# A change to a kernel

A Trainium2 kernel in Tile for eight cores. Each change is traced through the code before it is run; then its result is given, and at the end why.

## The inputs

From the reference program:

~~~python
kernel_name = 'mk_early_fusion_d1_tok_img1024_r4_8d2848'
~~~

The reference program's inputs, by name, type and shape, before any split over the cores:

~~~text
x: bfloat16 [16, 3, 96, 96]
txt: bfloat16 [16, 128, 256]
L0_tok_W: bfloat16 [768, 256]
L0_tok_b: bfloat16 [256]
L0_tok_cls_token: bfloat16 [1, 1, 256]
L0_attn_W_qkv: bfloat16 [768, 256]
L0_attn_W_o: bfloat16 [256, 256]
L0_ffn_router_w: bfloat16 [256, 8]
L0_ffn_w1: bfloat16 [8, 256, 1024]
L0_ffn_b1: bfloat16 [8, 1024]
L0_ffn_w2: bfloat16 [8, 1024, 256]
L0_ffn_b2: bfloat16 [8, 256]
L0_ffn_gamma: bfloat16 [8, 256]
L0_ffn_beta: bfloat16 [8, 256]
~~~

## The kernel

This version passes the check below.

~~~python
import numpy as np
import ml_dtypes
import concourse.bass as bass
import concourse.tile as tile
from concourse import mybir
from concourse.libnrt import PhysicalAddress, get_fabric
from concourse.replica_groups import logical_to_physical_core_id
BF = mybir.dt.bfloat16
F32 = mybir.dt.float32
U32 = mybir.dt.uint32
ALU = mybir.AluOpType
ACTF = mybir.ActivationFunctionType
AX = mybir.AxisListType
D = 256
NT = 357
H = 16
NEG = -1.0e30
E = 8
C = 128
def input_shard_spec():
    ax = ("core_b", "core_a", "hbm")
    return {"x": (ax, None, None, None), "txt": (ax, None, None)}
def _tables():
    bf = ml_dtypes.bfloat16
    ident = np.eye(128)
    upper = np.triu(np.ones((128, 128)), 1)
    ones = np.ones((128, 128))
    iota1 = np.tile(np.arange(1, 129)[None, :], (128, 1))
    p = np.arange(128)
    negt = np.where(p[:, None] > p[None, :], NEG, 0.0)
    negi = np.where((p[:, None] % 64) > np.arange(64)[None, :], NEG, 0.0)
    ind = np.zeros((128, 128))
    for b in range(2):
        ind[0, 64 * b + 1 : 64 * b + 37] = 1
        ind[1, 64 * b] = 1
    pos = np.zeros(NT)
    for b in range(2):
        pos[b * 128 : (b + 1) * 128] = 37 + np.arange(128)
        pos[256 + 64 * b : 256 + 64 * b + 37] = np.arange(37)
    dd = p % 16
    freq = 10000.0 ** ((dd // 2 * 2) / 16.0)
    ang = pos[None, :] / freq[:, None]
    sgn = np.where(dd % 2 == 0, -1.0, 1.0)[:, None]
    cosT = np.cos(ang)
    sinT = np.sin(ang) * sgn
    blob0 = np.concatenate([ident, ind], axis=1).astype(bf)
    iota2 = np.repeat(iota1, 2, axis=1)
    blob = np.concatenate([cosT, sinT, negt, negi, upper, ones, iota2], axis=1).astype(bf)
    iota8 = np.tile(np.arange(8)[None, None, :], (128, 3, 1)).astype(np.float64)
    for r in list(range(37, 64)) + list(range(101, 128)):
        iota8[r, 2, :] = -1
    pm = np.stack([((p // 16) % 2 == 0), ((p // 16) % 2 == 1)], axis=1).astype(np.float64)
    f32 = np.concatenate([pm, iota8.reshape(128, 24), ident], axis=1).astype(np.float32)
    return blob0, blob, f32
def kernel(tc, ins, outs):
    nc = tc.nc
    out = outs[0]
    blob0_np, blob_np, f32_np = _tables()
    blob0_d = nc.inline_tensor(blob0_np, name="cblob0")
    blob_d = nc.inline_tensor(blob_np, name="cblob")
    f32_d = nc.inline_tensor(f32_np, name="cf32")
    def after(later, earlier):
        tc.add_manual_dep(
            later.ins, earlier.ins.name,
            mybir.DependencyInfo(mybir.DependencyClass.NoSync, mybir.DependencyReason.DATA),
            reason="bank order",
        )
    with tc.tile_pool(name="cst", bufs=1) as cst, tc.tile_pool(name="wk", bufs=2) as wk, \
            tc.tile_pool(name="py", bufs=1, space=bass.MemoryType.PSUM) as py:
        pa_cm = tc.tile_pool(name="pa", bufs=1, space=bass.MemoryType.PSUM)
        pools = {"ps": pa_cm.__enter__()}
        def big(name):
            return pools["ps"].tile([128, 1024], F32, name=name, tag="big", bufs=2)
        def small(name, shape=(128, 512), dt=F32):
            return pools["ps"].tile(list(shape), dt, name=name, tag="small", bufs=2)
        Y = [py.tile([128, 512], F32, name=f"Y{b}", tag=f"y{b}", bufs=1) for b in range(2)]
        class Pin:
            def __init__(self, eng):
                self.eng = eng
            def __getattr__(self, name):
                f = getattr(self.eng, name)
                return lambda *a, **k: tc.keep_in_program_order(f(*a, **k))
        ve, ac, te, pl = Pin(nc.vector), Pin(nc.scalar), Pin(nc.tensor), Pin(nc.gpsimd)
        mm = te.matmul
        blob0 = cst.tile([128, 256], BF, name="blob0")
        blob = cst.tile([128, blob_np.shape[1]], BF, name="blob")
        f32c = cst.tile([128, f32_np.shape[1]], F32, name="f32c")
        ident = blob0[:, 0:128]
        ind = blob0[0:2, 128:256]
        cosT = blob[:, 0:NT]
        sinT = blob[:, NT : 2 * NT]
        q0 = 2 * NT
        negt = blob[:, q0 : q0 + 128]
        negi = blob[:, q0 + 128 : q0 + 192]
        upper = blob[:, q0 + 192 : q0 + 320]
        ones = blob[:, q0 + 320 : q0 + 448]
        iota2 = blob[:, q0 + 448 : q0 + 704].rearrange("p (c two) -> p c two", two=2)
        pm = f32c[:, 0:2]
        i8 = f32c[:, 2:26].rearrange("p (t e) -> p t e", e=8)
        identf = f32c[:, 26:154]
        wz = cst.tile([128, 256], BF, name="wz")
        nc.vector.memset(wz[:], 0.0)
        def warm(n, start=False):
            for _ in range(n):
                mm(Y[1][:, 288:512], lhsT=wz[:, 0:128], rhs=wz[:, 0:224], start=start, stop=True, skip_group_check=True)
        warm(1, True)
        warm(15)
        X = cst.tile([48, 2, 1024], BF, name="X")
        Wt = cst.tile([48, 16, 256], BF, name="Wt")
        txt = cst.tile([128, 2, 256], BF, name="txt")
        bc = cst.tile([2, 256], BF, name="bc")
        wq = cst.tile([128, 6, 256], BF, name="wq")
        wo = cst.tile([128, 2, 256], BF, name="wo")
        mhalf = cst.tile([128, 2], F32, name="mhalf")
        pl.memset(mhalf[:, 0:1], -0.5)
        pl.memset(mhalf[:, 1:2], float(np.e))
        ve.memset(X[:, :, 0:16], 0.0)
        ve.memset(X[:, :, 592:1024], 0.0)
        xin = ins["x"]
        def load_x(eng, c, b):
            eng.dma_start(
                X[c * 16 : c * 16 + 16, b, 16:592].rearrange("i (hp w) -> i hp w", w=96),
                xin[b, c].rearrange("(hp i) w -> i hp w", i=16),
            )
        nc.scalar.dma_start(txt[:], ins["txt"].rearrange("b t d -> t b d"))
        nc.scalar.dma_start(wq[:], ins["L0_attn_W_qkv"].rearrange("(j p) i -> p j i", p=128))
        nc.sync.dma_start(blob0[:], blob0_d[:, :])
        for b in range(2):
            for c in range(3):
                load_x(nc.sync, c, b)
            if b == 0:
                nc.sync.dma_start(Wt[:], ins["L0_tok_W"].rearrange("(p j) e -> p j e", j=16))
        tc.keep_in_program_order(nc.scalar.preload_act_table(ACTF.Exp))
        nc.gpsimd.dma_start(blob[:], blob_d[:, :])
        nc.gpsimd.dma_start(f32c[:], f32_d[:, :])
        nc.sync.dma_start(bc[0:1, :], ins["L0_tok_b"].rearrange("(o e) -> o e", o=1))
        nc.sync.dma_start(bc[1:2, :], ins["L0_tok_cls_token"].rearrange("a b e -> (a b) e"))
        nc.sync.dma_start(wo[:], ins["L0_attn_W_o"].rearrange("(j p) i -> p j i", p=128))
        rwb = cst.tile([128, 2, 8], BF, name="rwb")
        nc.sync.dma_start(rwb[:], ins["L0_ffn_router_w"].rearrange("(k p) e -> p k e", p=128))
        b1r = cst.tile([64, 128], BF, name="b1r")
        nc.sync.dma_start(b1r[:], ins["L0_ffn_b1"].rearrange("e (j p) -> (e j) p", p=128))
        b2 = cst.tile([8, 256], BF, name="b2")
        nc.sync.dma_start(b2[:], ins["L0_ffn_b2"][:, :])
        def stats(src, eps, nm):
            st = wk.tile([128, 6], F32, name="st" + nm, tag="st", bufs=6)
            mv = wk.tile([128, 2], F32, name="mv" + nm, tag="mv", bufs=6)
            ve.bn_stats(st[:], src)
            ve.bn_aggr(mv[:], st[:])
            return mv
        def rstd(dst, mv, eps):
            veps = wk.tile([128, 1], F32, name="ve", tag="ve", bufs=6)
            ve.tensor_scalar(veps[:], mv[:, 1:2], eps, None, ALU.add)
            pl.tensor_tensor(dst, veps[:], mhalf[:, 0:1], ALU.pow)
        XT = cst.tile([128, 2, 384], BF, name="XT")
        xns = {}
        def ln1_stats(src):
            rs = wk.tile([128, 1], F32, name="rs1", tag="rs", bufs=6)
            mv = stats(src, 1e-5, "1")
            rstd(rs[:], mv, 1e-5)
            return mv, rs
        def ln1_apply(t, src, st):
            mv, rs = st
            xn = wk.tile([128, 256], BF, name="xn", tag="xn", bufs=3)
            ve.tensor_scalar(xn[:], src, mv[:, 0:1], rs[:], ALU.subtract, ALU.mult)
            xns[t] = xn
        def ln1_transpose(t, copy=None):
            pt = small("pxt", (128, 1024), BF)
            for kb in range(2):
                te.transpose(pt[:, kb * 128 : (kb + 1) * 128], xns[t][:, kb * 128 : (kb + 1) * 128], ident)
            (copy or ac.copy)(XT[:, :, t * 128 : (t + 1) * 128], pt[:, 0:256].rearrange("p (k t) -> p k t", k=2))
        Kr = cst.tile([128, 2, NT], BF, name="Kr")
        Qe = cst.tile([128, 2, NT], BF, name="Qe")
        Qo = cst.tile([128, 2, NT], BF, name="Qo")
        Qs = (Qe, Qo)
        def vproj(t, dsts, copy=None, pv=None):
            pv = small("pv") if pv is None else pv
            for kb in range(2):
                mm(pv[:, 0:256], lhsT=XT[:, kb, t * 128 : (t + 1) * 128], rhs=WT[:, kb, 512:768],
                   start=(kb == 0), stop=(kb == 1))
            for dst, lo, hi in dsts:
                (copy or ac.copy)(dst, pv[lo:hi, 0:256].rearrange("p (h d) -> p h d", d=16))
        def qk_mm(pq, lo, n, isq):
            jb = 0 if isq else 2
            for w, W in enumerate((WT, WS)):
                for j in range(2):
                    for kb in range(2):
                        mm(pq[:, w, j, :], lhsT=W[:, kb, (jb + j) * 128 : (jb + j + 1) * 128],
                           rhs=XT[:, kb, lo : lo + n], start=(kb == 0), stop=(kb == 1))
            return pq
        def rope_copy(pqv, n):
            cp = wk.tile([128, 2, 2, 256], BF, name="tcp", tag="tcp", bufs=2)
            for w in (1, 0):
                ac.copy(cp[:, w, :, 0:n], pqv[:, w, :, 0:n])
            return cp
        def rope_mult(src, lo, n, eng):
            ta = wk.tile([128, 2, 256], BF, name="ta", tag="ta", bufs=2)
            tb = wk.tile([128, 2, 256], BF, name="tb", tag="tb", bufs=2)
            cs = cosT[:, lo : lo + n].unsqueeze(1).to_broadcast([128, 2, n])
            sn = sinT[:, lo : lo + n].unsqueeze(1).to_broadcast([128, 2, n])
            eng.tensor_tensor(tb[:, :, 0:n], src[:, 1, :, 0:n], sn, ALU.mult)
            ve.tensor_tensor(ta[:, :, 0:n], src[:, 0, :, 0:n], cs, ALU.mult)
            return ta, tb
        def rope_sum(tt, n):
            ta, tb = tt
            qr = wk.tile([128, 2, 256], BF, name="qr", tag="qr", bufs=2)
            ve.tensor_tensor(qr[:, :, 0:n], ta[:, :, 0:n], tb[:, :, 0:n], ALU.add)
            return qr
        def rope_split(qr, lo, n):
            for par in range(2):
                ve.tensor_scalar(Qs[par][:, :, lo : lo + n], qr[:, :, 0:n], pm[:, par : par + 1], None, ALU.mult)
        def rope_add(tt, lo, n, isq):
            if isq:
                rope_split(rope_sum(tt, n), lo, n)
            else:
                ta, tb = tt
                ve.tensor_tensor(Kr[:, :, lo : lo + n], ta[:, :, 0:n], tb[:, :, 0:n], ALU.add)
        def raw_transpose(hv):
            tt = wk.tile([128, 256], BF, name="tt", tag="tt", bufs=4)
            pt = small("ptt", (128, 1024), BF)
            for kb in range(2):
                te.transpose(pt[:, kb * 128 : (kb + 1) * 128], hv[:, kb * 128 : (kb + 1) * 128], ident)
            return tt, pt
        WT = cst.tile([128, 2, 768], BF, name="WT")
        WS = cst.tile([128, 2, 512], BF, name="WS")
        WoT = cst.tile([128, 2, 256], BF, name="WoT")
        stat = [ln1_stats(txt[:, t, :]) for t in range(2)]
        V = cst.tile([128, 2, H, 17], BF, name="V")
        V2 = cst.tile([128, 2, H, 17], BF, name="V2")
        PII = cst.tile([128, H, 64], BF, name="PII")
        pl.memset(V[:, :, :, 16:17], 1.0)
        pl.memset(V2[:], 0.0)
        for b in range(2):
            pl.memset(V2[64 * b : 64 * b + 37, b, :, 16:17], 1.0)
        pl.memset(PII[:], 1.0)
        beta = cst.tile([128, 256], BF, name="beta")
        pl.memset(beta[:], 0.0)
        gam = cst.tile([128, 8, 256], BF, name="gam")
        w1s, w2s = [], []
        for e in range(E):
            w1 = cst.tile([128, 2, 1024], BF, name=f"w1_{e}")
            nc.sync.dma_start(w1[:], ins["L0_ffn_w1"][e].rearrange("(k p) f -> p k f", p=128))
            w2 = cst.tile([128, 8, 256], BF, name=f"w2_{e}")
            nc.sync.dma_start(w2[:], ins["L0_ffn_w2"][e].rearrange("(j p) d -> p j d", p=128))
            w1s.append(w1)
            w2s.append(w2)
            if e == 1:
                nc.sync.dma_start(beta[0:8, :], ins["L0_ffn_beta"][:, :])
                nc.sync.dma_start(
                    gam[:].rearrange("p e d -> p (e d)"),
                    ins["L0_ffn_gamma"].rearrange("e d -> (e d)").partition_broadcast(128),
                )
        TT = [[], [], []]
        raw = [raw_transpose(txt[:, t, :]) for t in range(2)]
        for t in range(2):
            ln1_apply(t, txt[:, t, :], stat[t])
            TT[t].append(raw[t][0])
            ve.tensor_copy(raw[t][0][:], raw[t][1][:, 0:256])
        warm(4)
        pwt = big("pwt")
        pts = [pwt[:, kb * 512 : kb * 512 + 512].bitcast(BF) for kb in range(2)]
        for kb in range(2):
            for j in range(6):
                te.transpose(pts[kb][:, j * 128 : (j + 1) * 128], wq[:, j, kb * 128 : (kb + 1) * 128], ident)
        ln1_transpose(0)
        ln1_transpose(1)
        warm(4)
        ve.tensor_copy(WT[:, 1, 0:512], pts[1][:, 0:512])
        ac.copy(WT[:, 0, 0:512], pts[0][:, 0:512])
        def swapped(kb):
            sv = WS[:, kb, :].rearrange("p (i two) -> p i two", two=2)
            pv = WT[:, kb, 0:512].rearrange("p (i two) -> p i two", two=2)
            ve.tensor_copy(sv[:, :, 0], pv[:, :, 1])
            ve.tensor_copy(sv[:, :, 1], pv[:, :, 0])
        swapped(1)
        swapped(0)
        ve.tensor_copy(WT[:, 1, 512:768], pts[1][:, 512:768])
        ac.copy(WT[:, 0, 512:768], pts[0][:, 512:768])
        qbuf = [big(f"pqk{i}") for i in range(2)]
        pk = qk_mm(qbuf[0][:].rearrange("p (w j n) -> p w j n", w=2, j=2), 0, 256, False)
        rk = rope_copy(pk, 256)
        pq = qk_mm(qbuf[1][:].rearrange("p (w j n) -> p w j n", w=2, j=2), 0, 256, True)
        rq = rope_copy(pq, 256)
        tk = rope_mult(rk, 0, 256, pl)
        pe = small("pe")
        Xv = X[:].rearrange("p b (t j) -> p b t j", j=16)
        for j in range(16):
            mm(pe[:, 0:256], lhsT=Xv[:, :, :, j], rhs=Wt[:, j, :], start=(j == 0), stop=False)
        mm(pe[:, 0:256], lhsT=ind, rhs=bc[:], start=False, stop=True)
        def hidx(g, kt, par):
            return kt * 8 + 2 * g + par
        order = [(g, kt, par) for g in range(4) for kt in range(2) for par in range(2)]
        PT = [cst.tile([128, H, 128], BF, name=f"PT{b}") for b in range(2)]
        PI = cst.tile([128, H, 128], BF, name="PI")
        def txt_mask(nm):
            sc = big(nm)
            for g2 in range(2):
                mm(sc[:, g2 * 512 : g2 * 512 + 512], lhsT=ident, rhs=negt.unsqueeze(1).to_broadcast([128, 4, 128]),
                   start=True, stop=False, skip_group_check=True)
            return sc
        def txt_score(b, gg, sc):
            for kt in range(2):
                for par in range(2):
                    for g2 in range(2):
                        g = gg * 2 + g2
                        o = g2 * 512 + (kt * 2 + par) * 128
                        mm(sc[:, o : o + 128],
                           lhsT=Kr[32 * g : 32 * g + 32, kt, b * 128 : b * 128 + 128],
                           rhs=Qs[par][32 * g : 32 * g + 32, kt, b * 128 : b * 128 + 128],
                           start=False, stop=True, tile_position=(32 * g, 0), skip_group_check=True)
            ac.activation(
                PT[b][:, gg * 8 : gg * 8 + 8, :].rearrange("p s q -> p (s q)"), sc[:], ACTF.Exp, scale=0.25)
        def av_txt(b):
            avv = Y[b][:, 0:272].rearrange("p (h d) -> p h d", d=17)
            for s, hh in enumerate(order):
                mm(avv[:, hidx(*hh), :], lhsT=PT[b][:, s, :], rhs=V[:, b, hidx(*hh), :],
                   start=(s == 0), stop=False, skip_group_check=True)
        def av_img(b, gg):
            avv = Y[b][:, 0:272].rearrange("p (h d) -> p h d", d=17)
            for s in range(gg * 8, gg * 8 + 8):
                mm(avv[:, hidx(*order[s]), :], lhsT=PI[0:101, s, :], rhs=V2[0:101, b, hidx(*order[s]), :],
                   start=False, stop=True, skip_group_check=True)
        def img_score(gg):
            sc = big("sc")
            for g2 in range(2):
                mm(sc[0:101, g2 * 512 : g2 * 512 + 148], lhsT=ident[:, 0:101],
                   rhs=negi[:, 0:37].unsqueeze(1).to_broadcast([128, 4, 37]),
                   start=True, stop=False, skip_group_check=True)
            for kt in range(2):
                for par in range(2):
                    for b in range(2):
                        m = 64 if b == 0 else 37
                        for g2 in range(2):
                            g = gg * 2 + g2
                            o = g2 * 512 + (kt * 2 + par) * 37
                            mm(sc[64 * b : 64 * b + m, o : o + 37],
                               lhsT=Kr[32 * g : 32 * g + 32, kt, 256 + 64 * b : 256 + 64 * b + m],
                               rhs=Qs[par][32 * g : 32 * g + 32, kt, 256 + 64 * b : 256 + 64 * b + 37],
                               start=False, stop=True, tile_position=(32 * g, 64 * b), skip_group_check=True)
            ac.activation(
                PII[0:101, gg * 8 : gg * 8 + 8, 0:37].rearrange("p (g s) q -> p g s q", g=2),
                sc[0:101, :].rearrange("p (g r) -> p g r", g=2)[:, :, 0:148].rearrange("p g (s q) -> p g s q", q=37),
                ACTF.Exp, scale=0.25)
        def cross_score(gg):
            sc = big("sc")
            for kt in range(2):
                for par in range(2):
                    for b in range(2):
                        m = 64 if b == 0 else 37
                        for g2 in range(2):
                            g = gg * 2 + g2
                            o = g2 * 512 + (kt * 2 + par) * 128
                            mm(sc[64 * b : 64 * b + m, o : o + 128],
                               lhsT=Kr[32 * g : 32 * g + 32, kt, 256 + 64 * b : 256 + 64 * b + m],
                               rhs=Qs[par][32 * g : 32 * g + 32, kt, b * 128 : b * 128 + 128],
                               start=True, stop=True, tile_position=(32 * g, 64 * b))
            ac.activation(
                PI[0:101, gg * 8 : gg * 8 + 8, :].rearrange("p s q -> p (s q)"), sc[0:101, :], ACTF.Exp, scale=0.25)
        bT = cst.tile([128, 80], F32, name="bT")
        b1T, b2T = bT[:, 0:64], bT[:, 64:80]
        rwc = cst.tile([128, 2, 8], F32, name="rwc")
        rws = cst.tile([128, 2, 2, 8], BF, name="rws")
        Wrf = cst.tile([128, 2, 8], F32, name="Wrf")
        Wrs = cst.tile([128, 2, 2, 8], BF, name="Wrs")
        h2s = cst.tile([128, 2, 256], BF, name="h2s")
        hsplit = [[txt[:, 0, :]], [txt[:, 1, :]], [h2s[:, 0, :], h2s[:, 1, :]]]
        def split(dh, dl, src):
            ve.tensor_copy(dh, src)
            ve.tensor_tensor(dl, src, dh, ALU.subtract)
        sc00 = txt_mask("sc00")
        tq = rope_mult(rq, 0, 256, ve)
        h2 = cst.tile([128, 256], F32, name="h2")
        qr = rope_sum(tq, 256)
        rope_add(tk, 0, 256, False)
        rope_split(qr, 0, 256)
        mv2e = stats(pe[:, 0:256], 1e-5, "1")
        ac.copy(h2[:], pe[:, 0:256])
        rs2e = wk.tile([128, 1], F32, name="rs1", tag="rs", bufs=6)
        rstd(rs2e[:], mv2e, 1e-5)
        stat2 = (mv2e, rs2e)
        for b in range(2):
            vproj(b, [(V[:, b, :, 0:16], 0, 128)], ve.tensor_copy, Y[b][:, 0:256])
        pr = small("prm")
        for kb in range(2):
            mm(pr[:, 0:8], lhsT=ones, rhs=rwb[:, kb, :], start=(kb == 0), stop=(kb == 1))
        sc01 = txt_mask("sc01")
        txt_score(0, 0, sc00)
        txt_score(0, 1, sc01)
        ln1_apply(2, h2[:], stat2)
        ln1_transpose(2, ve.tensor_copy)
        pim = [small(f"pqi{i}")[:, 0:404].rearrange("p (w j n) -> p w j n", w=2, j=2) for i in range(2)]
        for kb in range(2):
            ve.scalar_tensor_tensor(rwc[:, kb, :], pr[:, 0:8], -1.0 / 256, rwb[:, kb, :], ALU.mult, ALU.add)
        qk_mm(pim[0], 256, 101, False)
        qk_mm(pim[1], 256, 101, True)
        split(h2s[:, 0, :], h2s[:, 1, :], h2[:])
        sc10 = txt_mask("sc10")
        txt_score(1, 0, sc10)
        for i in range(2):
            rope_add(rope_mult(pim[i], 256, 101, ve), 256, 101, i == 1)
        sc11 = txt_mask("sc11")
        txt_score(1, 1, sc11)
        vproj(2, [(V2[64 * b : 64 * b + 37, b, :, 0:16], 64 * b, 64 * b + 37) for b in range(2)], ve.tensor_copy)
        pt = small("pwo", (128, 1024), BF)
        for kb in range(2):
            for j in range(2):
                te.transpose(
                    pt[:, kb * 256 + j * 128 : kb * 256 + (j + 1) * 128], wo[:, j, kb * 128 : (kb + 1) * 128], ident)
        te.transpose(pt[:, 512:576], b1r[:, :], ident[0:64, 0:64])
        for kb in range(2):
            te.transpose(pt[:, 576 + 8 * kb : 584 + 8 * kb], b2[:, kb * 128 : (kb + 1) * 128], ident[0:8, 0:8])
        img_score(0)
        img_score(1)
        split(rws[:, 0], rws[:, 1], rwc[:])
        ve.tensor_copy(WoT[:].rearrange("p k o -> p (k o)"), pt[:, 0:512])
        ve.tensor_copy(bT[:], pt[:, 512:592])
        cross_score(0)
        av_txt(0)
        cross_score(1)
        av = small("av")
        avv2 = av[:, 0:272].rearrange("p (h d) -> p h d", d=17)
        def av_image(avv2):
            for b in range(2):
                for s, hh in enumerate(order):
                    mm(avv2[64 * b : 64 * b + 64, hidx(*hh), :], lhsT=PII[0:101, s, :],
                       rhs=V2[0:101, b, hidx(*hh), :], start=True, stop=True)
        av_image(avv2)
        pw = small("pwr")
        for ob_ in range(2):
            for j in range(2):
                for s in range(2):
                    mm(pw[:, ob_ * 8 : ob_ * 8 + 8], lhsT=wo[:, j, ob_ * 128 : ob_ * 128 + 128], rhs=rws[:, s, j, :],
                       start=(j + s == 0), stop=(j + s == 2))
        ph2 = pw[:, 128:384].bitcast(BF)
        for k in range(2):
            for kb in range(2):
                te.transpose(ph2[:, (2 * k + kb) * 128 : (2 * k + kb + 1) * 128], h2s[:, k, kb * 128 : (kb + 1) * 128], ident)
        tt2 = cst.tile([128, 512], BF, name="tt2")
        TT[2] = [tt2[:, 0:256], tt2[:, 256:512]]
        OT = cst.tile([128, 2, 384], BF, name="OT")
        xbs = [cst.tile([128, 256], BF, name=f"xb{t}") for t in range(3)]
        rs2 = cst.tile([128, 3], F32, name="rs2")
        mb = cst.tile([128, 3, 8], BF, name="mb")
        oh = cst.tile([128, 2, 3, 8], BF, name="oh")
        dl = cst.tile([128, 3], F32, name="dl")
        pos1 = cst.tile([128, 3, 8], BF, name="pos1")
        G = cst.tile([128, 3, E // 2, C, 2], BF, name="G")
        mx = cst.tile([128, 3, 8], F32, name="mx")
        ix = cst.tile([128, 3, 8], U32, name="ix")
        seq = (0, 2, 1)
        ys = [Y[0][:, 0:256], Y[0][:, 256:512], Y[1][:, 0:256]]
        class Out:
            def __init__(self, t, avv, pl_, pot):
                self.t, self.avv = t, avv
                self.pot = pot.bitcast(BF)
                self.po, self.pl = ys[t], pl_
            def before(self):
                t = self.t
                todo = [(a[:, kb * 128 : kb * 128 + 128], rws[:, s, kb, :]) for a in TT[t] for s in range(2) for kb in range(2)]
                for k, (a, w) in enumerate(todo):
                    mm(self.pl, lhsT=a, rhs=w, start=(k == 0), stop=False, skip_group_check=True)
            def residual(self):
                for k, hv in enumerate(hsplit[self.t]):
                    mm(self.po, lhsT=ident, rhs=hv, start=(k == 0 and self.t != 1), stop=False, skip_group_check=True)
            def norm(self):
                rec = recs[:, self.t, :]
                ve.reciprocal(rec, self.avv[:, :, 16])
                ob = wk.tile([128, 256], BF, name="ob", tag="ob", bufs=3)
                ve.tensor_tensor(
                    ob[:].rearrange("p (h d) -> p h d", d=16), self.avv[:, :, 0:16],
                    rec.unsqueeze(2).to_broadcast([128, H, 16]), ALU.mult)
                self.ob = ob
            def transpose(self, copy):
                for kb in range(2):
                    te.transpose(self.pot[:, kb * 128 : (kb + 1) * 128], self.ob[:, kb * 128 : (kb + 1) * 128], ident)
                copy(OT[:, :, self.t * 128 : (self.t + 1) * 128], self.pot.rearrange("p (k t) -> p k t", k=2))
            def products(self):
                t = self.t
                for kb in range(2):
                    mm(self.po, lhsT=OT[:, kb, t * 128 : (t + 1) * 128], rhs=WoT[:, kb, :],
                       start=False, stop=False, skip_group_check=True)
                for s in range(2):
                    for kb in range(2):
                        mm(self.pl, lhsT=OT[:, kb, t * 128 : (t + 1) * 128], rhs=Wrs[:, s, kb, :],
                           start=False, stop=(s == 1 and kb == 1), skip_group_check=True)
            def stats(self):
                t = self.t
                st = wk.tile([128, 6], F32, name="st2", tag="st", bufs=6)
                ve.max(mx[:, t, :], self.pl)
                ve.bn_stats(st[:], self.po)
                ve.max_index(ix[:, t, :], mx[:, t, :], self.pl)
                ve.bn_aggr(mv2[:, t, :], st[:])
            def onehot(self, eng, lo, hi):
                eng.tensor_tensor(
                    G[:, self.t, lo:hi], iota2.unsqueeze(1).to_broadcast([128, hi - lo, C, 2]),
                    pos1[:, self.t, :].rearrange("p (e two) -> p e two", two=2)[:, lo:hi].unsqueeze(2)
                    .to_broadcast([128, hi - lo, C, 2]), ALU.is_equal)
            def ln_apply(self):
                t = self.t
                ve.tensor_scalar(xbs[t][:], self.po, mv2[:, t, 0:1], rs2[:, t : t + 1], ALU.subtract, ALU.mult)
            def ln_apply_act(self):
                t = self.t
                ac.activation(xbs[t][:], self.po, ACTF.Identity, bias=nb[:, t : t + 1], scale=rs2[:, t : t + 1])
        recs = cst.tile([128, 3, H], F32, name="recs")
        mv2 = cst.tile([128, 3, 2], F32, name="mv2")
        nb = cst.tile([128, 3], F32, name="nb")
        veps2 = cst.tile([128, 3], F32, name="veps2")
        def rstd2(t):
            ve.tensor_scalar(veps2[:, t : t + 1], mv2[:, t, 1:2], 1e-5, None, ALU.add)
            pl.tensor_tensor(rs2[:, t : t + 1], veps2[:, t : t + 1], mhalf[:, 0:1], ALU.pow)
        def onehots(lo, hi):
            ts = slice(lo, hi)
            for k in range(2):
                ve.tensor_tensor(
                    oh[:, k, ts, :], i8[:, ts, :], ix[:, ts, k : k + 1].to_broadcast([128, hi - lo, 8]), ALU.is_equal)
            ve.tensor_tensor(mb[:, ts, :], oh[:, 0, ts, :], oh[:, 1, ts, :], ALU.add)
        def shift(t):
            pl.tensor_scalar(nb[:, t : t + 1], mv2[:, t, 0:1], rs2[:, t : t + 1], -1.0, ALU.mult, ALU.mult)
        def count(t, pp):
            before = seq[: seq.index(t)]
            for k, u in enumerate(before):
                mm(pp[:, t, :], lhsT=ones, rhs=mb[:, u, :], start=(k == 0), stop=False)
            mm(pp[:, t, :], lhsT=upper, rhs=mb[:, t, :], start=(not before), stop=True)
        def place(lo, hi):
            ve.scalar_tensor_tensor(pos1[:, lo:hi, :], pp[:, lo:hi, :], 1.0, mb[:, lo:hi, :], ALU.add, ALU.mult)
        def avt(b):
            return Y[b][:, 0:272].rearrange("p (h d) -> p h d", d=17)
        def av_rest(gg):
            for s in range(8 * gg, 8 * gg + 8):
                mm(avt(1)[:, hidx(*order[s]), :], lhsT=PT[1][:, s, :], rhs=V[:, 1, hidx(*order[s]), :],
                   start=(s == 0), stop=(gg == 1), skip_group_check=True)
        X2 = small("X2")
        X0 = big("X0")
        X1 = big("X1")
        A2 = Out(2, avv2, X2[:, 384:392], av[:, 384:512])
        A0 = Out(0, avt(0), X0[:, 384:392], X0[:, 512:640])
        A1 = Out(1, avt(1), X1[:, 384:392], X1[:, 512:640])
        pp = X0[:, 640:664].rearrange("p (t e) -> p t e", e=8)
        def warm2(n):
            for _ in range(n):
                mm(av[:, 0:256], lhsT=wz[:, 0:128], rhs=wz[:, 0:256], start=True, stop=True)
        A2.norm()
        ve.tensor_copy(Wrf[:].rearrange("p k e -> p (k e)"), pw[:, 0:16])
        ac.copy(tt2[:], ph2)
        split(Wrs[:, 0], Wrs[:, 1], Wrf[:])
        av_rest(0)
        av_rest(1)
        av_img(0, 0)
        av_img(0, 1)
        A2.transpose(ac.copy)
        A0.norm()
        av_img(1, 0)
        av_img(1, 1)
        A1.norm()
        A0.before()
        A0.transpose(ac.copy)
        A2.before()
        A0.residual()
        A1.residual()
        A1.before()
        A1.transpose(ac.copy)
        tc.keep_in_program_order(nc.scalar.preload_act_table(ACTF.Gelu))
        A0.products()
        A0.stats()
        rstd2(0)
        shift(0)
        A2.residual()
        A2.products()
        A2.stats()
        rstd2(2)
        shift(2)
        A1.products()
        A1.stats()
        warm2(9)
        rstd2(1)
        shift(1)
        onehots(0, 3)
        count(0, pp)
        count(2, pp)
        count(1, pp)
        warm2(4)
        place(0, 3)
        for a in (A0, A2, A1):
            a.onehot(ve, 0, 1)
        A0.ln_apply_act()
        A2.ln_apply()
        A1.ln_apply_act()
        for a in (A0, A2, A1):
            a.onehot(ve, 1, 2)
        GT = cst.tile([128, E, 384], BF, name="GT")
        ex = cst.tile([128, 3], F32, name="ex")
        g12 = cst.tile([128, 2, 3], F32, name="g12")
        gt0 = cst.tile([128, 3, 8], F32, name="gt0")
        gt1 = cst.tile([128, 3, 8], F32, name="gt1")
        gb = cst.tile([128, 3, 8], BF, name="gb")
        def gates_exp():
            pl.tensor_tensor(dl[:], mx[:, :, 1], mx[:, :, 0], ALU.subtract)
            pl.tensor_tensor(dl[:], dl[:], rs2[:], ALU.mult)
            pl.tensor_tensor(ex[:], mhalf[:, 1:2].to_broadcast([128, 3]), dl[:], ALU.pow)
        def gates():
            ve.tensor_scalar(g12[:, 0, :], ex[:], 1.0, None, ALU.add)
            ve.reciprocal(g12[:, 0, :], g12[:, 0, :])
            ve.tensor_tensor(g12[:, 1, :], ex[:], g12[:, 0, :], ALU.mult)
            for k, gk in enumerate((gt0, gt1)):
                pl.tensor_tensor(
                    gk[:], oh[:, k], g12[:, k, :].unsqueeze(2).to_broadcast([128, 3, 8]), ALU.mult)
            pl.tensor_tensor(gb[:], gt0[:], gt1[:], ALU.add)
        gates_exp()
        XG = cst.tile([128, 2, E * C], BF, name="XG")
        XB = cst.tile([128, 2, E * C], BF, name="XB")
        def biased(e):
            for kb in range(2):
                ve.tensor_scalar(XB[:, kb, e * C : (e + 1) * C], XG[:, kb, e * C : (e + 1) * C],
                                 b2T[:, 8 * kb + e : 8 * kb + e + 1], None, ALU.add)
        def gather(ch):
            for kb in range(2):
                px = small("px")
                for n, t in enumerate(seq):
                    mm(px[:, 0:256], lhsT=xbs[t][:, kb * 128 : (kb + 1) * 128],
                       rhs=G[:, t, ch, :, :].rearrange("p c e -> p (c e)"), start=(n == 0), stop=(n == 2))
                dst = XG[:, kb, 2 * ch * C : 2 * (ch + 1) * C].rearrange("p (two c) -> p two c", two=2)
                srcv = px[:, 0:256].rearrange("p (c two) -> p two c", two=2)
                if ch == 0 and kb == 0:
                    ac.copy(dst, srcv)
                else:
                    ve.tensor_copy(dst, srcv)
        pa_cm.__exit__(None, None, None)
        pm_cm = tc.tile_pool(name="pm", bufs=1, space=bass.MemoryType.PSUM, reuse_waits="tile")
        pools["ps"] = pm_cm.__enter__()
        gather(0)
        gates()
        for a in (A0, A2, A1):
            a.onehot(ve, 2, 4)
        gs = cst.tile([128, 8], F32, name="gs")
        gT = cst.tile([128, 3, 128], BF, name="gT")
        pl.memset(gT[:], 0.0)
        def y_init():
            pt = small("pgt", (128, 1024), BF)
            for t in range(3):
                te.transpose(pt[0:8, t * 128 : (t + 1) * 128], gb[:, t, :], ident)
            ve.tensor_copy(gT[0:8].rearrange("p t q -> p (t q)"), pt[0:8, 0:384])
        def y_beta():
            for t in range(3):
                mm(ys[t], lhsT=gT[:, t, :], rhs=beta[:], start=False, stop=False, skip_group_check=True)
        def slots(e):
            pt = small("pgt2", (128, 1024), BF)
            for t in range(3):
                te.transpose(pt[:, t * 128 : (t + 1) * 128], G[:, t, e // 2, :, e % 2], ident)
            ve.tensor_copy(GT[:, e, :], pt[:, 0:384])
        def gate_slots():
            pg = small("pg")
            last = None
            for e in range(E):
                for n, t in enumerate(seq):
                    i = mm(pg[:, e : e + 1], lhsT=G[:, t, e // 2, :, e % 2], rhs=gb[:, t, e : e + 1], start=(n == 0), stop=(n == 2))
                    if last is not None:
                        after(i, last)
                    last = i
            ve.tensor_copy(gs[:], pg[:, 0:8])
        hTs, eos = {}, {}
        def up(e):
            hT = wk.tile([128, 8, C], BF, name="hT", tag="hT", bufs=2)
            halves = []
            for h in range(2):
                ph = pools["ps"].tile([128, 512], F32, name="ph", tag="ph", bufs=2)
                for kb in range(2):
                    for j in range(4):
                        jj = 4 * h + j
                        mm(ph[:, j * 128 : (j + 1) * 128], lhsT=w1s[e][:, kb, jj * 128 : (jj + 1) * 128],
                           rhs=XG[:, kb, e * C : (e + 1) * C], start=(kb == 0 and j == 0), stop=(kb == 1),
                           skip_group_check=True)
                halves.append(ph)
            for h in range(2):
                for j in range(4):
                    jj = 4 * h + j
                    ac.activation(hT[:, jj, :], halves[h][:, j * 128 : (j + 1) * 128], ACTF.Gelu,
                                  bias=b1T[:, e * 8 + jj : e * 8 + jj + 1])
            hTs[e] = hT
        def down(e, ahead=True):
            po = pools["ps"].tile([128, 512], F32, name="po2", tag="po", bufs=2)
            hT = hTs[e]
            for kb in range(2):
                mm(po[:, kb * 128 : (kb + 1) * 128], lhsT=XB[:, kb, e * C : (e + 1) * C], rhs=ident,
                   start=(kb == 0), stop=False, skip_group_check=True)
            for j in range(8):
                mm(po[:, 0:256], lhsT=hT[:, j, :], rhs=w2s[e][:, j, :], start=False, stop=(j == 7),
                   skip_group_check=True)
            mv = stats(po[:, 0:256], 1e-6, "3")
            rs = wk.tile([128, 1], F32, name="rs3", tag="rs", bufs=6)
            rstd(rs[:], mv, 1e-6)
            tmp = wk.tile([128, 256], F32, name="tmp", tag="tmp", bufs=2)
            ve.scalar_tensor_tensor(tmp[:], po[:, 0:256], mv[:, 0:1], gam[:, e, :], ALU.subtract, ALU.mult)
            if ahead and e + 2 < E:
                biased(e + 2)
            eo = wk.tile([128, 256], BF, name="eo", tag="eo", bufs=2)
            ve.tensor_scalar(eo[:], tmp[:], rs[:], gs[:, e : e + 1], ALU.mult, ALU.mult)
            eos[e] = eo
        def combine(e):
            for t in TS:
                mm(ys[t], lhsT=GT[:, e, t * 128 : (t + 1) * 128], rhs=eos[e][:],
                   start=False, stop=(e == E - 1), skip_group_check=True)
        okz = cst.tile([128, 3 * H], BF, name="okz")
        okh = cst.tile([128, 3 * H], BF, name="okh")
        over = cst.tile([128, 56], F32, name="over")
        worst = cst.tile([128, 1], F32, name="worst")
        flag = cst.tile([128, 1], mybir.dt.int32, name="flag")
        redo = []
        def unsafe_terms():
            rf = recs[:].rearrange("p t h -> p (t h)")
            pl.tensor_scalar(okz[:], rf, 1.0e-25, None, ALU.is_gt)
            pl.tensor_scalar(okh[:], rf, 1.0e25, None, ALU.is_lt)
            pl.tensor_tensor(okz[:], okz[:], okh[:], ALU.mult)
        def unsafe_flag():
            pf = small("pf")
            mm(pf[:, 0:48], lhsT=ones, rhs=okz[:], start=True, stop=True)
            for n, t in enumerate(seq):
                mm(pf[:, 48:56], lhsT=ones, rhs=mb[:, t, :], start=(n == 0), stop=(n == 2))
            ve.tensor_scalar(over[:, 0:48], pf[:, 0:48], 127.5, None, ALU.is_lt)
            ve.tensor_scalar(over[:, 48:56], pf[:, 48:56], C + 0.5, None, ALU.is_gt)
            ve.tensor_reduce(worst[:], over[:], AX.X, ALU.max)
            ve.tensor_copy(flag[:], worst[:])
        def load_flag():
            ET = mybir.EngineType
            loads, (v,) = nc.values_load_multi_w_load_instructions(
                flag[0:1, 0:1], engines=[ET.PE, ET.Activation, ET.DVE, ET.Pool], min_val=0, max_val=1,
                skip_runtime_bounds_check_because="the flag is the maximum of comparison results, 0 or 1",
            )
            for i in loads:
                tc.keep_in_program_order(i)
            redo.append(v)
        up(0)
        gate_slots()
        gather(1)
        biased(0)
        biased(1)
        up(1)
        slots(0)
        gather(2)
        down(0)
        for e in range(2, E):
            up(e)
            slots(e - 1)
            down(e - 1)
            combine(e - 2)
            if e == 4:
                gather(3)
                unsafe_terms()
            if e == 5:
                y_init()
                unsafe_flag()
            if e == 6:
                load_flag()
        slots(E - 1)
        down(E - 1)
        combine(E - 2)
        y_beta()
        combine(E - 1)
        S32 = cst.tile([128, 2, 165], F32, name="S32")
        P16 = cst.tile([128, 2, 165], BF, name="P16")
        m2 = cst.tile([128, 2], F32, name="m2")
        posf = cst.tile([128, 3, 8], F32, name="posf")
        def softmax_rows(n, w, sc, sv):
            ve.tensor_reduce(m2[0:n, :], sc, AX.X, ALU.max)
            ve.tensor_tensor(sv, sc, m2[0:n, :].unsqueeze(2).to_broadcast([n, 2, w]), ALU.subtract)
            ac.activation(P16[0:n, :, 0:w], sv, ACTF.Exp, scale=0.25)
        def robust():
            pool = pools["ps"]
            pl.memset(PI[:], 0.0)
            pl.memset(PII[:], 1.0)
            for s in range(0, H, 2):
                heads = [order[s], order[s + 1]]
                for b in range(2):
                    sc = small("sr")[:, 0:330].rearrange("p (u k) -> p u k", u=2)
                    mm(sc[:, :, 0:128], lhsT=negt, rhs=ident.unsqueeze(1).to_broadcast([128, 2, 128]),
                       start=True, stop=False, skip_group_check=True)
                    for u, (g, kt, par) in enumerate(heads):
                        q = Qs[par][32 * g : 32 * g + 32, kt, b * 128 : b * 128 + 128]
                        for lo, k0, n in ((0, b * 128, 128), (128, 256 + 64 * b, 37)):
                            mm(sc[:, u, lo : lo + n], lhsT=q, rhs=Kr[32 * g : 32 * g + 32, kt, k0 : k0 + n],
                               start=False, stop=True, tile_position=(32 * g, 0), skip_group_check=True)
                    softmax_rows(128, 165, sc, S32[:])
                    pt = pool.tile([128, 512], F32, name="ptr", tag="ph", bufs=2)
                    for u in range(2):
                        mm(pt[:, u * 128 : (u + 1) * 128], lhsT=P16[:, u, 0:128], rhs=ident, start=True, stop=True)
                    ve.tensor_copy(PT[b][:, s : s + 2, :].rearrange("p s q -> p (s q)"), pt[:, 0:256])
                    pt = pool.tile([128, 512], F32, name="ptr", tag="ph", bufs=2)
                    for u in range(2):
                        mm(pt[64 * b : 64 * b + 37, u * 128 : (u + 1) * 128], lhsT=P16[:, u, 128:165], rhs=ident,
                           start=True, stop=True)
                    ve.tensor_copy(PI[64 * b : 64 * b + 37, s : s + 2, :].rearrange("p s q -> p (s q)"),
                                   pt[64 * b : 64 * b + 37, 0:256])
                    sc = small("si")[0:37, 0:74].rearrange("p (u k) -> p u k", u=2)
                    mm(sc, lhsT=negt[:, 0:37], rhs=ident[:, 0:37].unsqueeze(1).to_broadcast([128, 2, 37]),
                       start=True, stop=False, skip_group_check=True)
                    for u, (g, kt, par) in enumerate(heads):
                        cs = slice(256 + 64 * b, 256 + 64 * b + 37)
                        mm(sc[:, u, :], lhsT=Qs[par][32 * g : 32 * g + 32, kt, cs],
                           rhs=Kr[32 * g : 32 * g + 32, kt, cs], start=False, stop=True,
                           tile_position=(32 * g, 0), skip_group_check=True)
                    softmax_rows(37, 37, sc, S32[0:37, :, 0:37])
                    pt = pool.tile([128, 512], F32, name="ptr", tag="ph", bufs=2)
                    for u in range(2):
                        mm(pt[64 * b : 64 * b + 37, u * 37 : u * 37 + 37], lhsT=P16[0:37, u, 0:37], rhs=ident[0:37, 0:37],
                           start=True, stop=True)
                    ve.tensor_copy(PII[64 * b : 64 * b + 37, s : s + 2, 0:37],
                                   pt[64 * b : 64 * b + 37, 0:74].rearrange("p (u q) -> p u q", u=2))
            av_txt(0)
            av_img(0, 0)
            av_img(0, 1)
            av_rest(0)
            av_rest(1)
            av_img(1, 0)
            av_img(1, 1)
            pa2 = pool.tile([128, 512], F32, name="pa2", tag="po", bufs=2)
            a2 = pa2[:, 0:272].rearrange("p (h d) -> p h d", d=17)
            av_image(a2)
            tiles = {}
            for t in seq:
                pp_ = pool.tile([128, 512], F32, name="pr2", tag="ph", bufs=2)
                pl_ = small("pl2")[:, 0:8]
                A = Out(t, a2 if t == 2 else avt(t), pl_, pp_[:, 0:128])
                tiles[t] = A
                A.norm()
                A.transpose(ve.tensor_copy)
            for t in seq:
                A = tiles[t]
                A.pl = small("pl2")[:, 0:8]
                A.before()
                A.residual()
                A.products()
                A.stats()
                rstd2(t)
            onehots(0, 3)
            pq = small("pq")[:, 0:24].rearrange("p (t e) -> p t e", e=8)
            for t in seq:
                count(t, pq)
            ve.scalar_tensor_tensor(posf[:], pq, 1.0, mb[:], ALU.add, ALU.mult)
            for t in seq:
                tiles[t].ln_apply()
            gates_exp()
            gates()
            y_init()
            y_beta()
            for r in range(-(-NT // C)):
                ve.tensor_scalar(pos1[:], posf[:], -float(C * r), None, ALU.add)
                for t in seq:
                    tiles[t].onehot(ve, 0, 4)
                for ch in range(E // 2):
                    gather(ch)
                gate_slots()
                for e in range(E):
                    biased(e)
                    up(e)
                    slots(e)
                    down(e, ahead=False)
                    combine(e)
        recv = [cst.tile([128, 8, 256], BF, name=f"recv{t}") for t in range(3)]
        fin = [r[:, 0] for r in recv]
        def finish():
            ve.tensor_copy(fin[2], ys[2])
            ac.copy(fin[0], ys[0])
            ac.copy(fin[1], ys[1])
        finish()
        with tc.If(redo[0] != 0, preferred_fallthrough_block=False):
            robust()
            finish()
        pm_cm.__exit__(None, None, None)
        ov = out.rearrange("(s m) t d -> m t s d", m=2)
        def slot(r):
            return ((r >> 1) & 1) * 4 + (r >> 2) * 2 + (r & 1)
        def store(eng, t, lo, hi, first, end):
            m, row = (t, 37) if t < 2 else (lo // 64, -lo)
            eng.dma_start(ov[m, row + lo : row + hi, first:end], recv[t][lo:hi, first:end])
        parts = [(2, 0, 37), (2, 64, 101), (0, 0, 128), (1, 0, 128)]
        arrivals = [(half, t) for half in range(2) for t in TS]
        with tc.collective(replica_groups=[list(range(8))], shared_outs=[r[:, 1:8] for r in recv], sems=len(arrivals)) as cc:
            sems = cc.sems
            SP, POOL = mybir.EngineType.SP, mybir.EngineType.Pool
            for arm in tc.SwitchCoreId([POOL, SP], n=128):
                me = arm.logical % 8
                base = arm.logical - me
                pas = [
                    PhysicalAddress.from_phys(logical_to_physical_core_id(base + r), node_id=arm.pa.node_id)
                    for r in range(8)
                ]
                p0 = pas[0]
                fab = get_fabric()
                mk = [fab.get_dma_mask(a.rid, int(a.se_id), p0.rid, int(p0.se_id)) for a in pas]
                if me != 0:
                    for t, lo, hi in parts:
                        k = arrivals.index(((me >> 1) & 1, t))
                        cc.remote_dma(
                            recv[t][lo:hi, slot(me)], fin[t][lo:hi],
                            remote_sem=sems[k], pid=p0.pnc, routing_id=p0.rid, dma_engine_mask=mk[me],
                        )
                else:
                    cc.wait_entry_barrier(synchronizes=[r[:, 1:8] for r in recv])
                    for t in (0, 1):
                        store(nc.sync, t, 0, 128, 0, 1)
                    for k, (half, t) in enumerate(arrivals):
                        mine = [p for p in parts if p[0] == t]
                        ranks = [r for r in range(1, 8) if (r >> 1) & 1 == half]
                        cc.wait_inc(
                            sems[k], len(mine) * sum(bin(mk[r]).count("1") for r in ranks),
                            acquire=[recv[t][:, slot(r) : slot(r) + 1] for r in ranks])
                        for _, lo, hi in mine:
                            store(nc.sync, t, lo, hi, 4 * half + (k in (1, 2)), 4 * half + 4)
TS = (2, 0, 1)
~~~

## The check

Each version is built for the chip and then run in the instruction-level simulator with its race detector on. The run must end, and the outputs must be finite and agree with the reference within bounds. A version can fail by a data race, a semaphore race, a deadlock, NaN or inf, wrong values, a read of memory that it has not written, or a refusal by the build. The simulator fills memory that was never written with NaN and refuses most reads of bytes that still belong to an earlier tile. Tile gives a tile its slot at its first write; tiles of one tag take their slots in the order in which the code first writes them, while other ready work may be reordered; a deadlock over slots is found when the kernel is built. The race detector takes semaphore waits and drains, with what follows from them, as order. Queue order serves between TensorE's matmuls and transposes, except in the row-tile case below; on another engine it does not order a compute instruction's write after an earlier compute instruction's read, whatever the distance. It also counts as data races, when nothing orders them, two engines on one PSUM bank and 32-partition quadrant, reads included; two matmuls from different row tiles of one tiling mode into one bank and quadrant; and two Pool instructions in which different Q7 cores both read or both write the same 16 partitions, the cores being counted from each operand's start partition. A wait on an engine's compute instruction covers its earlier compute instructions. Most reads of SBUF or PSUM bytes last written under another tensor's name are refused, padding included.

## Change 1, to the kernel above

~~~diff
--- before.py
+++ after.py
@@ -50,7 +50,7 @@
     for r in list(range(37, 64)) + list(range(101, 128)):
         iota8[r, 2, :] = -1
     pm = np.stack([((p // 16) % 2 == 0), ((p // 16) % 2 == 1)], axis=1).astype(np.float64)
-    f32 = np.concatenate([pm, iota8.reshape(128, 24), ident], axis=1).astype(np.float32)
+    f32 = np.concatenate([pm, iota8.reshape(128, 24), ident, 1.0 + p[:, None]], axis=1).astype(np.float32)
     return blob0, blob, f32
 def kernel(tc, ins, outs):
     nc = tc.nc
@@ -66,6 +66,7 @@
             reason="bank order",
         )
     with tc.tile_pool(name="cst", bufs=1) as cst, tc.tile_pool(name="wk", bufs=2) as wk, \
+            tc.tile_pool(name="dr", bufs=1, space=bass.MemoryType.DRAM) as dr, \
             tc.tile_pool(name="py", bufs=1, space=bass.MemoryType.PSUM) as py:
         pa_cm = tc.tile_pool(name="pa", bufs=1, space=bass.MemoryType.PSUM)
         pools = {"ps": pa_cm.__enter__()}
@@ -97,7 +98,7 @@
         iota2 = blob[:, q0 + 448 : q0 + 704].rearrange("p (c two) -> p c two", two=2)
         pm = f32c[:, 0:2]
         i8 = f32c[:, 2:26].rearrange("p (t e) -> p t e", e=8)
-        identf = f32c[:, 26:154]
+        slot1 = f32c[:, 154:155]
         wz = cst.tile([128, 256], BF, name="wz")
         nc.vector.memset(wz[:], 0.0)
         def warm(n, start=False):
@@ -236,14 +237,16 @@
         beta = cst.tile([128, 256], BF, name="beta")
         pl.memset(beta[:], 0.0)
         gam = cst.tile([128, 8, 256], BF, name="gam")
-        w1s, w2s = [], []
-        for e in range(E):
-            w1 = cst.tile([128, 2, 1024], BF, name=f"w1_{e}")
-            nc.sync.dma_start(w1[:], ins["L0_ffn_w1"][e].rearrange("(k p) f -> p k f", p=128))
-            w2 = cst.tile([128, 8, 256], BF, name=f"w2_{e}")
-            nc.sync.dma_start(w2[:], ins["L0_ffn_w2"][e].rearrange("(j p) d -> p j d", p=128))
-            w1s.append(w1)
-            w2s.append(w2)
+        w1s = [cst.tile([128, 2, 1024], BF, name=f"w1_{e}") for e in range(E)]
+        w2s = [cst.tile([128, 8, 256], BF, name=f"w2_{e}") for e in range(E)]
+        def load_w1(e):
+            nc.sync.dma_start(w1s[e][:], ins["L0_ffn_w1"][e].rearrange("(k p) f -> p k f", p=128))
+        def load_w2(e):
+            nc.sync.dma_start(w2s[e][:], ins["L0_ffn_w2"][e].rearrange("(j p) d -> p j d", p=128))
+        for e in range(E - 1):
+            load_w1(e)
+            if e < E - 2:
+                load_w2(e)
             if e == 1:
                 nc.sync.dma_start(beta[0:8, :], ins["L0_ffn_beta"][:, :])
                 nc.sync.dma_start(
@@ -504,6 +507,9 @@
         recs = cst.tile([128, 3, H], F32, name="recs")
         mv2 = cst.tile([128, 3, 2], F32, name="mv2")
         nb = cst.tile([128, 3], F32, name="nb")
+        post = cst.tile([24, 128], BF, name="post")
+        prow = cst.tile([128, E * 384], BF, name="prow")
+        posd = dr.tile([24, 128], BF, name="posd")
         veps2 = cst.tile([128, 3], F32, name="veps2")
         def rstd2(t):
             ve.tensor_scalar(veps2[:, t : t + 1], mv2[:, t, 1:2], 1e-5, None, ALU.add)
@@ -579,12 +585,20 @@
         count(2, pp)
         count(1, pp)
         warm2(4)
+        A2.ln_apply()
         place(0, 3)
+        pst = X2[0:24, 0:64].bitcast(BF)
+        te.transpose(pst, pos1[:].rearrange("p t e -> p e t"), ident)
         for a in (A0, A2, A1):
             a.onehot(ve, 0, 1)
         A0.ln_apply_act()
-        A2.ln_apply()
         A1.ln_apply_act()
+        ac.copy(post[:], pst)
+        nc.sync.dma_start(posd[:, :], post[:])
+        nc.sync.dma_start(prow[:], posd[:, :].rearrange("r q -> (r q)").partition_broadcast(128))
+        load_w2(E - 2)
+        load_w1(E - 1)
+        load_w2(E - 1)
         for a in (A0, A2, A1):
             a.onehot(ve, 1, 2)
         GT = cst.tile([128, E, 384], BF, name="GT")
@@ -643,6 +657,8 @@
             for t in range(3):
                 mm(ys[t], lhsT=gT[:, t, :], rhs=beta[:], start=False, stop=False, skip_group_check=True)
         def slots(e):
+            ve.tensor_scalar(GT[:, e, :], prow[:, e * 384 : (e + 1) * 384], slot1[:, 0:1], None, ALU.is_equal)
+        def slots_again(e):
             pt = small("pgt2", (128, 1024), BF)
             for t in range(3):
                 te.transpose(pt[:, t * 128 : (t + 1) * 128], G[:, t, e // 2, :, e % 2], ident)
@@ -851,7 +867,7 @@
                 for e in range(E):
                     biased(e)
                     up(e)
-                    slots(e)
+                    slots_again(e)
                     down(e, ahead=False)
                     combine(e)
         recv = [cst.tile([128, 8, 256], BF, name=f"recv{t}") for t in range(3)]
~~~

### Trace

1. The hunks in order.
 - `_tables` appends column `1.0 + p[:, None]` to the fp32 table.
 - A DRAM pool `dr` opens.
 - `identf` goes; `slot1 = f32c[:, 154:155]` comes.
 - Weight tiles are created first. The loop loads w1 for 0..6 and w2 for 0..5.
 - New tiles are `post` [24,128] bf16, `prow` [128,3072] bf16 and `posd` [24,128] bf16 in DRAM.
 - `A2.ln_apply()` moves ahead of `place`. A transpose of `pos1` into `pst` (bank of `X2`), a ScalarE copy to `post`, two DMAs and three weight loads are added.
 - `slots` becomes one VectorE compare; the PSUM version stays as `slots_again`, used in `robust`.

2. Table width. The columns are pm 2, iota8 24, ident 128 and the new one, so 155, and the new column is index 154. The tile is `cst.tile([128, f32_np.shape[1]], F32, name="f32c")`, hence 155 wide, and its load covers all of it. Partition p holds p+1. `identf` has no other use in the text. This closes.

3. Weights: is one used without a load? Loop trips 0..5 load both, trip 6 loads w1 only, and trip 7 does not exist. Later come `load_w2(E - 2)`, `load_w1(E - 1)` and `load_w2(E - 1)`, that is w2_6, w1_7 and w2_7. All sixteen tiles are loaded once, in full. The code calls `up(7)` and `down(6)` after these loads, so Tile records the read after the write. The list comprehension names each tile `w1_{e}` with no tag, the form `PT{b}` and `xb{t}` also take with `bufs=1`, and each keeps its own slot there. The branch `if e == 1` for `beta` and `gam` still runs.

4. Space. The growth is `prow` 3072·2 = 6144 bytes, `post` 256 and 4 in `f32c`. A rough sum per partition: expert weights 65536; early constants and inputs about 22400; XT, Q/K, W tiles, V, PII, beta and gam about 20800; PT, PI, h2, h2s, tt2, OT, xbs and G about 24600; GT, XG, XB and gT about 15100; receive and softmax tiles about 14300; small ones about 3200; `wk` about 23100. That gives about 189000, and about 195500 with the growth. The Trainium skill's SBUF page gives about 208 KiB usable, 212992 bytes. The margin is about 17000, outside the close range. Fits.

5. The moved `A2.ln_apply()`. It reads `self.po` = `Y[1][:, 0:256]`, `mv2[:, 2]` and `rs2[:, 2:3]`, and writes `xb2`. `A2.stats()` and `rstd2(2)` come earlier in the code, so both operands are written. Does another engine touch the Y[1] bank then? `A2.products()` ended earlier, and `warm2` writes `av`, not Y. A0 and A1 read Y[0] on ScalarE, another bank. No conflict.

6. The transpose: `te.transpose(pst, pos1[:].rearrange("p t e -> p e t"), ident)`. The input is [128,8,3] bf16, with e stepping 1 element and t stepping 8, giving 24 columns. With out = in.T @ identity, the output is [24,128], and `X2[0:24, 0:64].bitcast(BF)` is 24 partitions by 128 bf16. Dtypes match. Is a two-free-dimension stationary operand accepted? `lhsT=Xv[:, :, :, j]` is a matmul stationary of that kind in the version that passes, with b and t dimensions. The Trainium skill does not state a shape check inside the builder's transpose, so a small doubt remains. The skill's PSUM page warns that a 2-byte transpose writes pairs as 4-byte words and misplaces odd runs; here the output is unit step, 128 long and starts on a word, so each element lands at its own address.

7. The bank of `X2`. The transpose clears the has_written bits of the bank. Is any group there still open? `A2.pl` = `X2[:, 384:392]` was finished by `A2.products()`. It was read by `ve.max` and `ve.max_index`, before `place` on VectorE, and the transpose waits for `pos1` from `place`. So no VectorE read overlaps. `ac.copy(post[:], pst)` waits for the transpose, and rows 0..23 are wholly written. Afterwards the bank passes to pool `pm`, whose tiles wait for the earlier tile's accessors. Does this lock? TensorE has the transpose ahead of `gather(0)`, and ScalarE has `ac.copy(post...)` ahead of the gather copy. The chain runs forward only.

8. Index order. Row r of `post` is e·3 + t, because e is the outer dimension. Flattened, token q of tile t for expert e sits at (3e+t)·128 + q = 384e + 128t + q. `slots(e)` takes `prow[:, e * 384 : (e + 1) * 384]`, so column 128t+q is `pos1[q,t,e]`. For e = 0, t = 0 this starts at 0; for e = 3, t = 2 at 1408; for e = 7, t = 2 it ends at 3072. The old form gave GT[c,e,128t+q] = G[q,t,e//2,c,e%2], which is `iota2` c+1 equal to `pos1[q,t,e]`. The new form compares with slot1[c] = c+1. They are identical.

9. Values. Unrouted tokens and padding rows have `mb` 0, so pos1 = 0, which never equals 1..128. Integers 1..128 are exact in bf16, and larger ones round to values above 128. Transpose and DMAs keep the bits. Equal results.

10. The DRAM round trip. `nc.sync.dma_start(posd[:, :], post[:])` is followed by a read of `posd` into `prow`. The skill's DMA page says the same queue does not order such a pair; a completion semaphore must. `posd` is a Tile pool tile, so Tile tracks the read after write and emits that wait. All 24·128 elements are written under that name before the read. The source broadcast has step 0, and a source may repeat. The destination names each byte once. No cast occurs.

11. Could the Sync queue stall something needed for `post`? If issued in order, it waits on `ac.copy(post...)`, which depends on scores, stats and counts. Those inputs (`wo`, `rwb`, `b1r`, early weights) are issued before. The three late loads follow and feed only `up(7)`, `down(6)` and `down(7)`. No cycle.

12. The compare. `ve.tensor_scalar(GT[:, e, :], prow[...], slot1[:, 0:1], None, ALU.is_equal)` has one bf16 SBUF tensor and a [P,1] fp32 pointer scalar, all starting at partition 0. Pointer scalars may have their own dtype, so it is legal. GT is read by `combine(e)` on TensorE, after the write by Tile's tracking. Removing `pgt2` from the main path shortens the `small` chain: px, px, pg, px, ... Each tile is still emptied by a copy that precedes the next need in both pinned orders. No wait is orphaned.

13. The rare branch. `slots_again(e)` rewrites GT from G after `pos1` and G are recomputed; `prow` is not used there. `GT` and `pgt2` exist as before. Consistent.

14. Weighing. No fault was found. The riskiest access is the DRAM read of `posd` behind its write, closed because `posd = dr.tile([24, 128], BF, name="posd")` is tracked by Tile. Behind it stands the transpose with a rearranged three-dimensional input, whose only doubt is an unseen shape check. The forecast is that the version passes.

Verdict before the run: it passes the check (chance of passing: 87 in 100).

### Result

The version was refused by the build.

~~~text
AssertionError: matmul: the stationary operand (lhsT) lowers to [[24, 128], [1, 8], [8, 3]], which must be a [K, M] pattern with exactly one free dimension (got 3 dims including the partition dim); slice or rearrange lhsT so its free dims merge (the compiler back end: "RHS AP can only have one free dimension")
~~~

## Trying a fix

The builder refuses the stationary operand of a matmul: `[24, 128]` is the partition step and count, then come two free dimensions, 8 of step 1 and 3 of step 8. That is `pos1[:].rearrange("p t e -> p e t")` in the transpose into `pst`. Count 3 at step 8 cannot merge as the inner dimension under count 8 at step 1. The passing `lhsT=Xv[:, :, :, j]` does merge, since 64 tokens of step 16 make the step 1024 of b. A repair that keeps this one transpose has to give it a single free dimension of 24 and keep the token map. Reading `pos1` as stored gives row 8t+e, so with both DMAs left as they are expert e is picked out of `prow` in that order. VectorE takes the stepped view directly, which leaves both DMAs contiguous. The other added operands have no such pattern.

~~~diff
--- before.py
+++ after.py
@@ -589,5 +589,5 @@
         place(0, 3)
         pst = X2[0:24, 0:64].bitcast(BF)
-        te.transpose(pst, pos1[:].rearrange("p t e -> p e t"), ident)
+        te.transpose(pst, pos1[:].rearrange("p t e -> p (t e)"), ident)
         for a in (A0, A2, A1):
             a.onehot(ve, 0, 1)
@@ -658,5 +658,8 @@
                 mm(ys[t], lhsT=gT[:, t, :], rhs=beta[:], start=False, stop=False, skip_group_check=True)
         def slots(e):
-            ve.tensor_scalar(GT[:, e, :], prow[:, e * 384 : (e + 1) * 384], slot1[:, 0:1], None, ALU.is_equal)
+            ve.tensor_scalar(
+                GT[:, e, :].rearrange("p (t q) -> p t q", t=3),
+                prow[:].rearrange("p (t e q) -> p t e q", t=3, e=E)[:, :, e, :],
+                slot1[:, 0:1], None, ALU.is_equal)
         def slots_again(e):
             pt = small("pgt2", (128, 1024), BF)
~~~

The flattened view of `pos1` is one free dimension of 24 at step 1. Token q of tile t for expert e then lies in `prow` at 1024t + 128e + q, and the new view writes it to GT column 128t + q, as before. No tile grows. The compare has 128 by 3 by 128 elements on both sides. The remaining risk is a fault hidden by the refusal, chiefly in the DRAM tile or the reused bank of `X2`; neither shows one on reading. Chance of passing: 86 in 100.

The patched version passed the check.

The run confirms that the build takes the flattened operand and that the outputs agree; the patched version was not run on a chip. The patch cures the fault, adds no wait and keeps the DRAM round trip. It gives up only the contiguous slice of `prow` in `slots`. Storing `pos1` as `[128, 8, 3]` would be another place, with `place`, `onehot` and the write of `pos1` in `robust` to follow. The two hunks were tested together, not alone.

## Why change 1 failed

The rule is the message's: a stationary operand has "exactly one free dimension". The data of a TensorE transpose is that operand, and two free dimensions merge only when the outer step equals the inner step times the inner count. Before the change, `slots` transposed slices of `G` with one free dimension, so the rule held. The build refused the failing version, so no program exists and nothing reaches a chip.

The trace in hindsight. Step 6 went wrong. It took the strides rightly and then leaned on "`lhsT=Xv[:, :, :, j]` is a matmul stationary of that kind in the version that passes", a view that it did not multiply out. The `G` slices used as stationary operands, such as `G[:, t, e // 2, :, e % 2]`, also have a single free dimension, so they are no precedent for two. The step did name the shape check as a doubt, and step 14 repeated it, but the forecast was still a pass.

Step 8 derived the row order 3e+t, and step 9 equal values, through a transpose that cannot be built. In the patched version the rows of `post`, `posd` and `prow` stand in the order 8t+e, and `slots` picks expert e out of them.

To carry over. When a change passes a rearranged view as the stationary operand of a matmul or as the data of a TensorE transpose, multiply out its steps and counts to see whether the free dimensions merge into one. Do the same for any operand cited as a precedent.
